# A change to a kernel

A Trainium2 kernel in raw Bass. Each change is traced through the code before it is run; then its result is given, and at the end why.

## The inputs

The reference program's inputs, by name, type and shape:

~~~text
L0_attn_inputs: float32 [32, 256, 128]
L0_attn_Wq: float32 [128, 64]
L0_attn_Wk: float32 [128, 64]
L0_attn_Wg1: float32 [128, 16]
L0_attn_Wg2: float32 [16, 64]
L0_attn_Wv: float32 [128, 128]
L0_attn_Wg: float32 [128, 128]
L0_attn_bg: float32 [128]
L0_attn_Wo: float32 [128, 128]
L0_ffn_gate_w: float32 [8, 128]
L0_ffn_w1: float32 [8, 128, 512]
L0_ffn_w2: float32 [8, 512, 128]
~~~

## The kernel

This version passes the check below. Parts that the changes do not touch are left out, as marked.

~~~python
from contextlib import ExitStack
import concourse.bass as bass
import numpy as np
from concourse import mybir
F32 = mybir.dt.float32
F32R = mybir.dt.float32r
BF16 = mybir.dt.bfloat16
I32 = mybir.dt.int32
U32 = mybir.dt.uint32
ALU = mybir.AluOpType
ACT = mybir.ActivationFunctionType
AX = mybir.AxisListType
P = 128
D = 128
H, DK, DV = 16, 4, 8
HK = H * DK
NB, L = 32, 256
TOKENS = NB * L
E, F = 8, 512
# ... lines 20 to 22 left out
UNIT = 512
TL = UNIT // P
UNITS = TOKENS // UNIT
XB = 4
G = 4
TS = 256
ST = TS // P
TILES = (2 * TOKENS - E) // TS + E
REGION = TOKENS + TS
RB = 4
DUMP = E * REGION
ROW = D + 3
F_DEST, F_EXPERT, F_DIFF = D, D + 1, D + 2
NOWHERE = 1.0e6
CG = 4
TT = TOKENS // P
GROUPS = TT // CG
RC = 8
class Step:
    def __init__(self, i, c, m=2):
        self.i, self.c, self.m = i, c, m
    def __add__(self, k):
        return Step(self.i, self.c + k, self.m)
    def __sub__(self, k):
        return Step(self.i, self.c - k, self.m)
    @property
    def n(self):
        return self.i * self.m + self.c
    def of(self, k):
        return self.c % k
    def turns(self, k):
        return self.i * (self.m // k) + self.c // k
    @property
    def par(self):
        return self.of(2)
    @property
    def half(self):
        return self.turns(2)
def wait(eng, sem, value):
    if isinstance(value, int) and value <= 0:
        return
    eng.wait_ge(sem, value)
def steps(eng, first, loop_from, loop_to, last, m, body):
    loop_to -= (loop_to - loop_from) % m
    for s in range(first, loop_from):
        body(Step(s // m, s % m, m), s)
    with eng.Fori(loop_from // m, loop_to // m) as i:
        for c in range(m):
            body(Step(i, c, m), None)
    for s in range(loop_to, last + 1):
# ... lines 73 to 80 stand in the diff
            return ctx.enter_context(nc.sbuf_tensor(name, shape, dt))
        def sb_twice(name, rounded, shape):
            with nc.sbuf_tensor(name, shape, F32) as first:
                pass
            return first, sb(rounded, shape, F32R)
        def sem(name):
            return ctx.enter_context(nc.semaphore(name))
        rows = nc.dram_tensor("expert_rows", (DUMP + TS, ROW), F32).ap()
        ybuf = nc.dram_tensor("expert_out", (2 * TOKENS, D), F32).ap()
# ... lines 90 to 106 stand in the diff
        tri_b = sb("tri_b", [P, 2, P], BF16)
        WK, WQ, WG, WD, WV = range(5)
        wx = sb("wx", [P, WV + G, P])
        wxp = sb("wxp", [P, 2, WV + G, P], F32R)
        wg1t = sb("wg1t", [16, P])
        wg2 = sb("wg2", [16, HK])
        eps = sb("eps", [P, 2])
# ... lines 114 to 120 stand in the diff
        soft = sb("soft", [P, UNIT])
        dec = sb("dec", [P, 2, UNIT])
        kv = sb("kv", [P, G, UNIT])
        state, state_r = sb_twice("state", "state_r", [P, 2, G, UNIT])
        gate = sb("gate", [P, 2, UNIT])
        osq = sb("osq", [P, UNIT])
# ... lines 127 to 129 left out
        on = sb("on", [P, 2, UNIT])
        go = sb("go", [P, UNIT])
        st6 = sb("st6", [P, TL, 6])
        mv = sb("mv", [P, TL, 2])
# ... lines 134 to 142 stand in the diff
        mask = sb("mask", [P, 2, TL + 1, E], BF16)
        sbase = sb("sbase", [P, TL, E])
# ... lines 145 to 151 stand in the diff
        padi = sb("padi", [P, E], I32)
        cnti = sb("cnti", [P, E], I32)
        cnts = sb("cnts", [P, E], I32)
# ... lines 155 to 173 left out
        y0 = state[:].rearrange("p u g (t d) -> p (u g) t d", d=D)
        y1 = w1s[:].rearrange("p r (t d) -> p r t d", d=D)
        cs6 = sb("cs6", [P, CG, 6])
# ... lines 177 to 180 left out
        const_in = sem("const_in")
        expert_in = sem("expert_in")
        dump_in = sem("dump_in")
        x_in = [sem(f"x_in{k}") for k in range(XB)]
        setup_pool = sem("setup_pool")
        setup_dve, late_dve = sem("setup_dve"), sem("late_dve")
# ... lines 187 to 193 stand in the diff
            sem(s) for s in ("abs_sb", "sexp_sb", "sln_sb", "lsd_sb", "dec_sb", "gate_sb"))
        kv_sb, scan_sb, qst_sb = sem("kv_sb"), sem("scan_sb"), sem("qst_sb")
        o_ps, osq_sb, hss_sb, hln_sb, hrs_sb, on_sb = (
            sem(s) for s in ("o_ps", "osq_sb", "hss_sb", "hln_sb", "hrs_sb", "on_sb"))
        on_t, go_sb, wo_ps = sem("on_t"), sem("go_sb"), sem("wo_ps")
# ... lines 199 to 205 stand in the diff
        scattered = [sem("scattered0"), sem("scattered1")]
        cnt_ps, tchain, pad_sb, table_sb, padded = (
            sem(s) for s in ("cnt_ps", "tchain", "pad_sb", "table_sb", "padded"))
        rows_in = [sem(f"rows_in{k}") for k in range(RB)]
        bx_ps, bx_sb, bw_sb = sem("bx_ps"), sem("bx_sb"), sem("bw_sb")
        h_ps, h_sb, yo_ps, yo_sb = (sem(s) for s in ("h_ps", "h_sb", "yo_ps", "yo_sb"))
        fth_sb, fchain, field_read = sem("fth_sb"), sem("fchain"), sem("field_read")
        returned = [sem(f"returned{k}") for k in range(RB)]
        y_in = [sem(f"y_in{k}") for k in range(RC)]
        ya_ps, yr_sb, cchain, cln_sb, crs_sb, csh_sb, co_sb, cl_sb = (
            sem(s) for s in ("ya_ps", "yr_sb", "cchain", "cln_sb", "crs_sb", "csh_sb", "co_sb", "cl_sb"))
# ... lines 217 to 223 stand in the diff
            eng.sem_inc(pool_passed if eng is nc.gpsimd else dve_passed, 1)
        @block.sync
        def _(sp):
            def load_x(s, k):
# ... lines 228 to 235 stand in the diff
            for k in range(1, XB):
                load_x(Step(0, k, XB), k)
            sp.dma_start(w1s[:], w1.rearrange("e d f -> d e f")).then_inc(expert_in, 16)
            for e in range(E):
                sp.dma_start(w2s[:, e], w2[e].rearrange("(t p) d -> p t d", p=P)).then_inc(expert_in, 16)
            sp.wait_ge(setup_pool, 4)
            sp.dma_start(rows[DUMP:DUMP + TS, :].rearrange("(p t) d -> p t d", p=P), padrow[:]).then_inc(dump_in, 16)
            steps(sp, XB, XB, UNITS, UNITS - 1, XB, load_x)
            sp.wait_ge(pad_sb, 1)
# ... lines 245 to 262 left out
            for r, q in enumerate(returned):
                sp.wait_ge(q, len(range(r, TILES, RB)) * ST * 16)
            yv = ybuf.rearrange("(c p t) d -> c p (t d)", c=2, p=P)
            def load_y(s):
                if s < GROUPS:
                    wait(sp, ya_ps if s > RC else yr_sb, max(s - RC, 1) if s >= RC else 0)
                    for c, buf in enumerate((y0, y1)):
                        sp.dma_start(buf[:, s % RC].rearrange("p t d -> p (t d)"),
                                     yv[c, :, s * CG * D:(s + 1) * CG * D]).then_inc(y_in[s % RC], 16)
# ... lines 272 to 278 stand in the diff
                load_y(s + RC)
                store(s)
            sp.wait_ge(stored, GROUPS * 16)
        @block.gpsimd
        def _(pool):
            nc.gpsimd.memset(padrow[:, :, 0:D], 0.0).then_inc(setup_pool, 1)
            nc.gpsimd.memset(padrow[:, :, F_DIFF:ROW], 0.0).then_inc(setup_pool, 1)
            nc.gpsimd.memset(padrow[:, :, F_DEST:F_DEST + 1], NOWHERE).then_inc(setup_pool, 1)
# ... lines 287 to 310 stand in the diff
                s = s - 2
                pool.wait_ge(yo_sb, (s.n + 1) * ST)
                settle(pool)
                for t in range(ST):
                    pool.indirect_dma_start(
                        out=ybuf, out_offset=bass.IndirectOffsetOnAxis(ap=fdst[:, s.of(RB), t:t + 1], axis=0),
                        in_=yo[:, s.of(RB), t, :], in_offset=None, bounds_check=2 * TOKENS - 1,
# ... lines 318 to 324 stand in the diff
        @block.scalar
        def _(act):
            nc.scalar.preload_act_table_set("natural_log_exp_and_others")
# ... lines 328 to 336 stand in the diff
                act.wait_ge(d_ps, s.n + 1)
                wait(act, dec_sb, s.n)
                nc.scalar.activation(soft[:], dbank, ACT.Abs).then_inc(abs_sb, 1)
            def softplus(s, k):
# ... lines 341 to 343 left out
                nc.scalar.activation(soft[:], soft[:], ACT.Exp, scale=-1.0).then_inc(sexp_sb, 1)
                act.wait_ge(sexp_sb, s.n + 1)
                nc.scalar.activation(soft[:], soft[:], ACT.Ln, bias=1.0).then_inc(sln_sb, 1)
# ... lines 347 to 380 left out
            def head_root(s, k):
                if has(k, 0, UNITS):
                    act.wait_ge(hss_sb, s.n + 1)
                    wait(act, on_sb, s.n)
                    root(hss[:], hln[:], hrs[:], eps[:, 1:2], hln_sb, hrs_sb, s.n)
            def layer_root(s, k):
                if has(k, 0, UNITS):
                    act.wait_ge(lchain, (s.n + 1) * 8)
                    wait(act, y_sb, s.n * TL)
                    root(mv[:, :, 1], lln[:], lrs[:], eps[:, 0:1], lln_sb, lrs_sb, s.n)
            def layer_apply(s, k):
# ... lines 392 to 442 stand in the diff
                if k == UNITS:
                    split_lead()
                softplus(s + 1, kn)
                layer_root(s - 1, k1)
            steps(act, *SA, body)
# ... lines 448 to 457 left out
            def weigh(s, k):
# ... lines 459 to 464 left out
                for t in range(ST):
                    nc.scalar.activation(yo[:, s.of(RB), t, :], ps[:, 5 + s.par, t * D:(t + 1) * D], ACT.Copy,
                                         scale=fw[:, s.of(RB), t:t + 1]).then_inc(yo_sb, 1)
# ... lines 468 to 479 left out
            def final_root(s):
                if s < GROUPS:
                    act.wait_ge(cchain, (s + 1) * (2 * CG))
                    wait(act, cl_sb, s - 1)
                    root(cmv[:, s % 2, :, 1], cln[:], crs[:, s % 2], eps[:, 0:1], cln_sb, crs_sb, s)
            def final_apply(s):
                if not 0 <= s < GROUPS:
# ... lines 487 to 493 stand in the diff
                final_root(s)
                final_apply(s - 1)
        @block.tensor
        def _(pe):
            pe.wait_ge(const_in, 16 * len(CONSTS))
            def turn(bank, src, tiles, done):
# ... lines 500 to 510 stand in the diff
                    if done is k_ps and m == 2:
                        pe.wait_ge(xrest_sb, s.n + 1)
                    mm = nc.tensor.matmul(bank, wxp[:, a, w, :], xt[:, s.par, b], start=(m == 0), stop=(m == 2))
                mm.then_inc(done, 1)
            def keys(s, k):
                if has(k, 0, UNITS):
                    pe.wait_ge(xt_sb, s.n + 1)
                    wait(pe, kv_sb, s.n * G)
# ... lines 519 to 531 left out
            def values(s, k, g):
                if has(k, 0, UNITS):
                    free = (k_sb, lsd_sb, q_sb, kv_sb)[g]
                    pe.wait_ge(free, s.n * G + 1 if g == 3 else s.n + 1)
                    project(s, vbank[g], WV + g, v_ps)
            def heads(s, k):
                if not has(k, 0, UNITS):
# ... lines 539 to 544 stand in the diff
                                              cen[:, g, :], start=(g == 0), stop=(g == G - 1))
                mm.then_inc(o_ps, 1)
# ... lines 547 to 587 stand in the diff
                    nc.tensor.matmul(pbank[:, t * E:], tri_b[:, 1, :], m[:, 0:(TL - t) * E],
                                     start=False, stop=False)
                for t in range(TL):
                    mm = nc.tensor.matmul(pbank[:, t * E:(t + 1) * E], tri_b[:, 1, :], m[:, TL * E:],
                                          start=False, stop=(t == TL - 1))
                mm.then_inc(pos_ps, 1)
# ... lines 594 to 620 stand in the diff
            steps(pe, 0, XB, UNITS - 2, UNITS + 1, XB, body)
            pe.wait_ge(carry_sb, UNITS + 1)
            nc.tensor.matmul(obank[:, 0:E], tri_b[:, 1, :], mask[:, UNITS % 2, TL, :], start=True, stop=True
                             ).then_inc(cnt_ps, 1)
            def turn_rows(s, k):
                if has(k, 0, TILES):
                    pe.wait_ge(rows_in[s.of(RB)], (s.turns(RB) + 1) * 16)
                    wait(pe, bx_sb, (s.n - 1) * 2)
                    turn(ps[:, 4 + 3 * s.par, :], lambda t: xl[:, s.of(RB), t, 0:D], ST, bx_ps)
            def hidden(s, k):
# ... lines 631 to 635 left out
                for f in range(FT):
                    for m, (a, b) in enumerate(PARTS):
                        mm = nc.tensor.matmul(ps[:, 2 * s.par + f // 2, (f % 2) * TS:(f % 2 + 1) * TS],
# ... lines 639 to 642 left out
            def outputs(s, k):
# ... lines 644 to 648 left out
                for t in range(ST):
                    for f in range(FT):
                        mm = nc.tensor.matmul(
# ... lines 652 to 657 left out
            def bodyb(s, k):
                k1, k2, kn = (None,) * 3 if k is None else (k - 1, k - 2, k + 1)
# ... lines 660 to 673 left out
        def _(dve):
# ... lines 675 to 690 left out
            dve.wait_ge(setup_dve, 7 + G)
            v.tensor_tensor(wxp[:, 1, 0:WV], wx[:, 0:WV], wxp[:, 0, 0:WV].bitcast(F32), ALU.subtract
                            ).then_inc(setup_dve, 1)
            def log_sigmoid_d(s, k):
                if has(k, 0, UNITS):
                    dve.wait_ge(sln_sb, s.n + 1)
                    v.scalar_tensor_tensor(out=soft[:], in0=dbank, scalar=0.0, in1=soft[:], op0=ALU.min,
                                           op1=ALU.subtract).then_inc(lsd_sb, 1)
# ... lines 699 to 705 stand in the diff
                    dve.wait_ge(w1hi_sb, n + 1)
                    v.tensor_tensor(w1lo[:, e:e + 2, :], w1s[:, e:e + 2, :], w1hi[:, e:e + 2, :].bitcast(F32),
                                    ALU.subtract).then_inc(w1lo_sb, 1)
            def keys_values(s, k, g):
                if has(k, 0, UNITS):
                    if g == 0:
                        dve.wait_ge(k_sb, s.n + 1)
                    dve.wait_ge(v_ps, s.n * G + g + 1)
                    wait(dve, scan_sb, (s.n - 1) * G + g + 1)
                    v.tensor_tensor(kv[:, g], vbank[g], ks[:, s.par], ALU.mult).then_inc(kv_sb, 1)
# ... lines 716 to 735 left out
            def head_apply(s, k):
                if has(k, 0, UNITS):
                    dve.wait_ge(hrs_sb, s.n + 1)
                    wait(dve, on_t, s.n - 1)
                    v.scalar_tensor_tensor(out=on[:, s.par].rearrange("p (h e) -> p h e", e=DV),
                                           in0=obank.rearrange("p (h e) -> p h e", e=DV), scalar=DV ** 0.5,
                                           in1=hrs[:].unsqueeze(2).to_broadcast([P, TL * H, DV]),
                                           op0=ALU.mult, op1=ALU.mult).then_inc(on_sb, 1)
            def apply_gate(s, k):
                if has(k, 0, UNITS):
                    dve.wait_ge(on_t, s.n + 1)
                    dve.wait_ge(gate_sb, s.n + 1)
                    wait(dve, wo_ps, s.n)
                    v.tensor_tensor(go[:], tbank, gate[:, s.par], ALU.mult).then_inc(go_sb, 1)
            def layer_stats(s, k):
                if not has(k, 0, UNITS):
# ... lines 752 to 758 stand in the diff
                    v.bn_aggr(mv[:, t, :], st6[:, t, :]).then_inc(lchain, 1)
            def layer_shift(s, k):
                if has(k, 0, UNITS):
                    dve.wait_ge(lrs_sb, s.n + 1)
                    wait(dve, y_sb, s.n * TL)
                    v.scalar_tensor_tensor(out=lsh[:], in0=mv[:, :, 0], scalar=-1.0, in1=lrs[:],
                                           op0=ALU.mult, op1=ALU.mult).then_inc(lsh_sb, 1)
# ... lines 766 to 775 stand in the diff
                dve.wait_ge(rchain, s.n * 9 + TL)
# ... lines 777 to 786 stand in the diff
                dve.wait_ge(rchain, s.n * 9 + 8)
# ... lines 788 to 793 stand in the diff
                dve.wait_ge(rchain, (s.n + 1) * 9)
                v.tensor_tensor(mask[:, s.par, 0:TL], oneh[:, :, 0, :], oneh[:, :, 1, :], ALU.add).then_inc(mask_sb, 1)
            def mask_sums(s, k):
                if not has(k, 0, UNITS):
                    return
                dve.wait_ge(mask_sb, s.n + 1)
                dve.wait_ge(carry_sb, s.n + 1)
                wait(dve, pos_ps, s.n)
                with nc.allow_low_precision(reason="counts up to TT are exact"):
                    v.tensor_reduce(mask[:, 1 - s.par, TL, :], mask[:, s.par].rearrange("p t e -> p e t"), AX.X,
                                    ALU.add).then_inc(carry_sb, 1)
            def slots(s, k):
                if not has(k, 0, UNITS):
                    return
                dve.wait_ge(pos_ps, s.n + 1)
                v.tensor_tensor(sbase[:], pbank.rearrange("p (t e) -> p t e", e=E),
                                iota_e[:, 1:2, :].to_broadcast([P, TL, E]), ALU.add).then_inc(schain, 1)
                dve.wait_ge(schain, s.n * 2 + 1)
                v.tensor_tensor(sprod[:], oneh[:], sbase[:].unsqueeze(2).to_broadcast([P, TL, 2, E]), ALU.mult
                                ).then_inc(schain, 1)
                dve.wait_ge(schain, s.n * 2 + 2)
                if k is None or k >= 2:
                    dve.wait_ge(scattered[s.par], s.half * (TL * 2 * 16))
# ... lines 817 to 859 stand in the diff
                n[0] += 1
                ins.then_inc(tchain, 1)
                dve.wait_ge(tchain, n[0])
            def over_t(a):
                return a.unsqueeze(1).to_broadcast([P, TILES, E])
            def over_e(a):
                return a.unsqueeze(2).to_broadcast([P, TILES, E])
            dve.wait_ge(cnt_ps, 1)
            v.tensor_tensor(padi[:], obank[:, 0:E], iota_e[:, 1, :], ALU.add).then_inc(pad_sb, 1)
            link(v.tensor_scalar(cnti[:], obank[:, 0:E], float(TS - 1), None, ALU.add))
            link(v.tensor_scalar(cnts[:], cnti[:], TS.bit_length() - 1, None, ALU.arith_shift_right))
            link(v.tensor_copy(ntf[:], cnts[:]))
            link(v.tensor_tensor_scan(tend[:], iota_e[:, 2, :], ntf[:], 0.0, ALU.mult, ALU.add))
            link(v.scalar_tensor_tensor(out=tstep[:], in0=ntf[:], scalar=-float(TS), in1=iota_e[:, 3, :],
                                        op0=ALU.mult, op1=ALU.add))
            link(v.tensor_tensor(tge[:], over_e(iot[:]), over_t(tend[:]), ALU.is_ge))
            link(v.tensor_tensor(tgs[:], tge[:], over_t(tstep[:]), ALU.mult))
            v.tensor_reduce(texp[:], tge[:], AX.X, ALU.add).then_inc(tchain, 1)
# ... lines 878 to 881 left out
            v.tensor_scalar(row_i[:], trow[:], float(DUMP), None, ALU.min).then_inc(table_sb, 1)
# ... lines 883 to 922 left out
            def bodyb(s, k):
                kn = None if k is None else k + 1
                split_rows(s + 1, kn)
                copy_weights(s + 1, kn)
                fields(s, k)
            steps(dve, *SB, bodyb)
# ... lines 929 to 943 stand in the diff
                dve.wait_ge(yr_sb, s + 1)
# ... lines 945 to 951 stand in the diff
                dve.wait_ge(cchain, s * (2 * CG) + CG)
                wait(dve, csh_sb, s - 1)
                settle(dve)
                for t in range(CG):
                    v.bn_aggr(cmv[:, s % 2, t, :], cs6[:, t, :]).then_inc(cchain, 1)
            def final_shift(s):
# ... lines 958 to 960 left out
                wait(dve, co_sb, (s - 1) * (CG - 1))
                wait(dve, cl_sb, s - 1)
                v.scalar_tensor_tensor(out=csh[:, s % 2], in0=cmv[:, s % 2, :, 0], scalar=-1.0, in1=crs[:, s % 2],
                                       op0=ALU.mult, op1=ALU.mult).then_inc(csh_sb, 1)
# ... lines 965 to 969 left out
_OUT = (P, TT, D)
def kernel(L0_attn_inputs, L0_attn_Wq, L0_attn_Wk, L0_attn_Wg1, L0_attn_Wg2, L0_attn_Wv, L0_attn_Wg, L0_attn_bg,
           L0_attn_Wo, L0_ffn_gate_w, L0_ffn_w1, L0_ffn_w2):
    import concourse.bacc as _bacc
# ... lines 974 to 980 stand in the diff
    }
    head_of_row = np.tile(np.repeat(np.arange(H), DK), 2)
    j_of_row = np.repeat(np.arange(2), HK)
    head_of_col, dv_of_col = np.repeat(np.arange(H), DV), np.tile(np.arange(DV), H)
    same_head = head_of_row[:, None, None] == head_of_col[None, None, :]
    same_dv = (2 * np.arange(G)[None, :, None] + j_of_row[:, None, None]) == dv_of_col[None, None, :]
    center = (same_head * (same_dv - 1.0 / DV)).astype(f32)
    triangle = np.stack([np.triu(np.ones((P, P), f32), 1), np.ones((P, P), f32)], 1)
    steps_ = np.where(np.arange(E) < E - 1, REGION, 2 * DUMP)
    numbers = np.broadcast_to(np.stack([np.arange(E), np.arange(E) * REGION, np.ones(E), steps_]).astype(f32),
                              (P, 4, E))
    def beside(widths, *parts):
        parts = [np.asarray(a).reshape(P, n) for a, n in zip(parts, widths.values(), strict=True)]
        return np.ascontiguousarray(np.concatenate(parts, 1))
# ... lines 995 to 1003 stand in the diff
    out = nc.dram_tensor("out", _OUT, F32, kind="ExternalOutput").ap()
    build(nc, out=out, **aps)
    r = _run(nc, [arrays], core_ids=[0])
    return r.results[0]["out"].transpose(1, 0, 2).reshape(np.asarray(L0_attn_inputs).shape)
~~~

## The check

Each version is built for the chip and then run in the instruction-level simulator with its race detector on. The run must end, and the outputs must be finite and agree with the reference within bounds. A version can fail by a data race, a semaphore race, a deadlock, NaN or inf, wrong values, a read of memory that it has not written, or a refusal by the build. The simulator fills memory that was never written with NaN and refuses most reads of bytes that still belong to an earlier tile. The race detector takes semaphore waits and drains, with what follows from them, as order. Queue order serves between TensorE's matmuls and transposes, except in the row-tile case below; on another engine it does not order a compute instruction's write after an earlier compute instruction's read, whatever the distance. It also counts as data races, when nothing orders them, two engines on one PSUM bank and 32-partition quadrant, reads included; two matmuls from different row tiles of one tiling mode into one bank and quadrant; and two Pool instructions in which different Q7 cores both read or both write the same 16 partitions, the cores being counted from each operand's start partition. A wait on an engine's compute instruction covers its earlier compute instructions. Most reads of SBUF or PSUM bytes last written under another tensor's name are refused, padding included.

## Change 1, to the kernel above

~~~diff
--- before.py
+++ after.py
@@ -73,8 +73,9 @@
         body(Step(s // m, s % m, m), s)
 def has(s, k, count):
     return s is None or 0 <= s - k < count
-SETUP = {"ident": P, "Wg1": 16, "Wv": D, "bg": 1}
-OTHERS = {"center": G * P, "tri": 2 * P, "numbers": 4 * E, "Wo": D, "gate_w": E}
+DE = D + E
+SETUP = {"ident": P, "gate_w": E, "Wg1": 16, "Wv": D, "bg": 1}
+OTHERS = {"center": G * P, "tri": 2 * P, "numbers": 4 * E, "WoT": D, "Wo": D, "Wo_gate": E}
 def build(nc, x, projections, setup, others, Wg2, w1, w2, out):
     with ExitStack() as ctx:
         def sb(name, shape, dt=F32):
@@ -90,17 +91,20 @@
         ps = ctx.enter_context(nc.psum_tensor("ps", [P, 8, 512], F32))
         kbank, dbank, zbank, qbank = (ps[:, b, :] for b in range(4))
         vbank = (kbank, dbank, qbank, kbank)
-        tbank, obank, wbank = ps[:, 4, :], ps[:, 5, :], ps[:, 6, :]
-        lbank = ps[:, 7, 0:TL * E]
-        pbank = ps[:, 7, 64:64 + TL * E]
+        tbank, obank = ps[:, 4, :], ps[:, 5, :]
+        wrows = [ps[:, 6 + t // 2, t % 2 * DE:(t % 2 + 1) * DE] for t in range(TL)]
+        wbank, lbank = [w[:, 0:D] for w in wrows], [w[:, D:DE] for w in wrows]
+        pbank = obank[:, 0:TL * E]
         def columns(name, widths):
             whole, parts, at = sb(name, [P, sum(widths.values())]), [], 0
             for width in widths.values():
                 parts.append(whole[:, at:at + width])
                 at += width
             return whole, parts
-        setup_c, (idn, wg1, wv_c, bgc) = columns("setup_c", SETUP)
-        others_c, (cen, tri_f, iota_e, wo, gw) = columns("others_c", OTHERS)
+        setup_c, (idn, gw, wg1, wv_c, bgc) = columns("setup_c", SETUP)
+        others_c, (cen, tri_f, iota_e, wot, wo, wogw) = columns("others_c", OTHERS)
+        idn_gw = setup_c[:, 0:DE]
+        wo_wogw = others_c[:, sum(OTHERS.values()) - DE:]
         wv = wv_c.rearrange("p (g j h) -> p g j h", g=G, j=2)
         cen = cen.rearrange("p (g d) -> p g d", g=G)
         iota_e = iota_e.rearrange("p (n e) -> p n e", e=E)
@@ -114,7 +118,7 @@
         w1s, w1lo = sb_twice("w1s", "w1lo", [P, E, F])
         w1hi = sb("w1hi", [P, E, F], F32R)
         w2s = sb("w2s", [P, E, FT, D])
-        xs = sb("xs", [P, XB, TL, D])
+        xs = sb("xs", [P, XB, UNIT])
         xt = sb("xt", [P, 2, 2, UNIT], F32R)
         ks = sb("ks", [P, 2, UNIT])
         qs = sb("qs", [P, 2, UNIT])
@@ -134,9 +138,8 @@
         lln = sb("lln", [P, TL])
         lrs = sb("lrs", [P, TL])
         lsh = sb("lsh", [P, TL])
-        ys = sb("ys", [P, 2, TL, ROW])
-        yres = sb("yres", [P, TT, D])
-        yt = sb("yt", [P, UNIT])
+        yres = sb("yres", [P, TT, ROW])
+        diff = sb("diff", [P, TL])
         m8 = sb("m8", [P, TL, 8])
         i8 = sb("i8", [P, TL, 8], U32)
         oneh = sb("oneh", [P, TL, 2, E])
@@ -145,7 +148,6 @@
         sprod = sb("sprod", [P, TL, 2, E])
         slot = sb("slot", [P, 2, TL * 2], I32)
         dest_i = sb("dest_i", [P, TT], I32)
-        dest = sb("dest", [P, TT])
         padrow = sb("padrow", [P, ST, ROW])
         iot_i = sb("iot_i", [P, TILES], I32)
         iot = sb("iot", [P, TILES])
@@ -187,7 +189,7 @@
         pool_passed, dve_passed = sem("pool_passed"), sem("dve_passed")
         wg1t_ps = sem("wg1t_ps")
         wdec_ps = sem("wdec_ps")
-        xt_ps, xt_sb, xrest_sb = sem("xt_ps"), sem("xt_sb"), sem("xrest_sb")
+        xt_sb, xrest_sb = sem("xt_sb"), sem("xrest_sb")
         k_ps, d_ps, q_ps, z_ps, v_ps = (sem(s) for s in ("k_ps", "d_ps", "q_ps", "z_ps", "v_ps"))
         k_sb, q_sb = sem("k_sb"), sem("q_sb")
         abs_sb, sexp_sb, sln_sb, lsd_sb, dec_sb, gate_sb = (
@@ -199,7 +201,8 @@
         lchain, lln_sb, lrs_sb, lsh_sb, y_sb = (
             sem(s) for s in ("lchain", "lln_sb", "lrs_sb", "lsh_sb", "y_sb"))
         w1hi_sb, w1lo_sb = sem("w1hi_sb"), sem("w1lo_sb")
-        y_t, yt_sb, lg_ps, yres_sb = sem("y_t"), sem("yt_sb"), sem("lg_ps"), sem("yres_sb")
+        gw_ps, gw_sb, wogw_ps, diff_sb = (
+            sem(s) for s in ("gw_ps", "gw_sb", "wogw_ps", "diff_sb"))
         rchain, mask_sb = sem("rchain"), sem("mask_sb")
         carry_sb, pos_ps, schain, slot_sb, field_sb, ef_sb, dest_sb = (
             sem(s) for s in ("carry_sb", "pos_ps", "schain", "slot_sb", "field_sb", "ef_sb", "dest_sb"))
@@ -217,7 +220,7 @@
         ysum_sb, stored = sem("ysum_sb"), sem("stored")
         CONSTS = [(setup_c[:], setup), (wg2[:], Wg2), (wx[:, WK:WG + 1, :], projections), (others_c[:], others)]
         SET_UP = 8 + G
-        SA = (0, 4, UNITS - 2, UNITS + 1, 2)
+        SA = (0, XB, UNITS - 2, UNITS + 1, XB)
         SB = (0, 4, TILES - 1, TILES + 1, RB)
         block = ctx.enter_context(nc.Block())
         def settle(eng):
@@ -228,8 +231,7 @@
                 if not has(k, 0, UNITS):
                     return
                 wait(sp, wo_ps, s.n - XB + 1)
-                sp.dma_start(xs[:, s.of(XB)], x[bass.ds(s.n, 1)].rearrange("u p t d -> (u p) t d")
-                             ).then_inc(x_in[s.of(XB)], 16)
+                sp.dma_start(xs[:, s.of(XB)], x[bass.ds(s.n, 1)].rearrange("u p n -> (u p) n")).then_inc(x_in[s.of(XB)], 16)
             load_x(Step(0, 0, XB), 0)
             for dst, src in CONSTS:
                 sp.dma_start(dst, src).then_inc(const_in, 16)
@@ -272,7 +274,7 @@
             def store(s):
                 sp.wait_ge(co_sb, (s + 1) * (CG - 1))
                 sp.wait_ge(cl_sb, s + 1)
-                sp.dma_start(out[:, s * CG:(s + 1) * CG, :], yres[:, s * CG:(s + 1) * CG, :]).then_inc(stored, 16)
+                sp.dma_start(out[:, s * CG:(s + 1) * CG, :], yres[:, s * CG:(s + 1) * CG, 0:D]).then_inc(stored, 16)
             for s in range(RC):
                 load_y(s)
             for s in range(GROUPS):
@@ -287,24 +289,21 @@
             nc.gpsimd.memset(padrow[:, :, F_EXPERT:F_EXPERT + 1], -1.0).then_inc(setup_pool, 1)
             nc.gpsimd.iota(iot_i[:], [[1, TILES]], base=0, channel_multiplier=0).then_inc(setup_pool, 1)
             nc.gpsimd.iota(dest_i[:], [[1, TT]], base=TOKENS // 2, channel_multiplier=TT).then_inc(setup_pool, 1)
-            def scatter(s, k):
-                if not has(k, 0, UNITS):
-                    return
-                pool.wait_ge(y_sb, (s.n + 1) * TL)
-                pool.wait_ge(field_sb, s.n + 1)
-                pool.wait_ge(ef_sb, s.n + 1)
-                pool.wait_ge(dest_sb, s.n + 1)
-                pool.wait_ge(slot_sb, s.n + 1)
+            def scatter(s):
+                pool.wait_ge(y_sb, (s + 1) * TL)
+                pool.wait_ge(field_sb, s + 1)
+                pool.wait_ge(ef_sb, s + 1)
+                pool.wait_ge(dest_sb, 1)
+                pool.wait_ge(slot_sb, s + 1)
                 settle(pool)
                 for t in range(TL):
                     for c in range(2):
                         m = 2 * t + c
                         pool.indirect_dma_start(
-                            out=rows, out_offset=bass.IndirectOffsetOnAxis(ap=slot[:, s.par, m:m + 1], axis=0),
-                            in_=ys[:, s.par, t, :], in_offset=None).then_inc(scattered[s.par], 16)
-            def body(s, k):
-                scatter(s - 2, None if k is None else k - 2)
-            steps(pool, *SA, body)
+                            out=rows, out_offset=bass.IndirectOffsetOnAxis(ap=slot[:, s % 2, m:m + 1], axis=0),
+                            in_=yres[:, s * TL + t, :], in_offset=None).then_inc(scattered[s % 2], 16)
+            for s in range(UNITS):
+                scatter(s)
             def give_back(s, k):
                 if not has(k, 2, TILES):
                     return
@@ -318,7 +317,7 @@
                         oob_is_err=False).then_inc(returned[s.of(RB)], 16)
             steps(pool, *SB, give_back)
             for s in range(GROUPS):
-                last = yres[:, s * CG + CG - 1, :]
+                last = yres[:, s * CG + CG - 1, 0:D]
                 pool.wait_ge(csh_sb, s + 1)
                 nc.gpsimd.tensor_scalar(last, last, crs[:, s % 2, CG - 1:CG], csh[:, s % 2, CG - 1:CG],
                                         ALU.mult, ALU.add).then_inc(cl_sb, 1)
@@ -328,9 +327,9 @@
             act.wait_ge(const_in, 16 * len(CONSTS))
             def copy_xt(s, k):
                 if has(k, 0, UNITS):
-                    act.wait_ge(xt_ps, s.n + 1)
+                    act.wait_ge(x_in[s.of(XB)], (s.turns(XB) + 1) * 16)
                     wait(act, v_ps, (s.n - 1) * G)
-                    nc.scalar.activation(xt[:, s.par, 0], tbank, ACT.Copy).then_inc(xt_sb, 1)
+                    nc.scalar.activation(xt[:, s.par, 0], xs[:, s.of(XB)], ACT.Copy).then_inc(xt_sb, 1)
             def softplus_in(s, k):
                 if not has(k, 0, UNITS):
                     return
@@ -392,51 +391,33 @@
                 if not has(k, 0, UNITS):
                     return
                 act.wait_ge(lsh_sb, s.n + 1)
-                if k is None or k >= 2:
-                    act.wait_ge(scattered[s.par], s.half * (TL * 2 * 16))
-                    act.wait_ge(yres_sb, s.n - 1)
-                    act.wait_ge(y_t, s.n - 1)
                 for t in range(TL):
-                    nc.scalar.activation(ys[:, s.par, t, 0:D], wbank[:, t * D:(t + 1) * D], ACT.Identity,
-                                         bias=lsh[:, t:t + 1], scale=lrs[:, t:t + 1]).then_inc(y_sb, 1)
+                    nc.scalar.activation(yres[:, bass.ds(s.n * TL + t, 1), 0:D].rearrange("p a d -> p (a d)"),
+                                         wbank[t], ACT.Identity, bias=lsh[:, t:t + 1], scale=lrs[:, t:t + 1]
+                                         ).then_inc(y_sb, 1)
             def split_lead():
                 act.wait_ge(expert_in, 16 * (1 + E))
                 for e in range(0, E, 2):
                     nc.scalar.activation(w1hi[:, e:e + 2, :], w1s[:, e:e + 2, :], ACT.Copy).then_inc(w1hi_sb, 1)
-            def copy_yt(s, k):
-                if has(k, 0, UNITS):
-                    act.wait_ge(y_t, s.n + 1)
-                    wait(act, lg_ps, s.n)
-                    nc.scalar.activation(yt[:], tbank, ACT.Copy).then_inc(yt_sb, 1)
-            def keep_y(s, k):
-                if has(k, 0, UNITS):
-                    act.wait_ge(y_sb, (s.n + 1) * TL)
-                    nc.scalar.activation(yres[:, bass.ds(s.n * TL, TL), :], ys[:, s.par, :, 0:D],
-                                         ACT.Copy).then_inc(yres_sb, 1)
             def row_fields(s, k):
                 if not has(k, 0, UNITS):
                     return
                 act.wait_ge(rchain, s.n * 9 + 8)
-                if k is None or k >= 2:
-                    act.wait_ge(scattered[s.par], s.half * (TL * 2 * 16))
-                nc.scalar.activation(ys[:, s.par, :, F_DEST], dest[:, bass.ds(s.n * TL, TL)], ACT.Copy
-                                     ).then_inc(dest_sb, 1)
-                nc.scalar.activation(ys[:, s.par, :, F_EXPERT], i8[:, :, 0], ACT.Copy).then_inc(ef_sb, 1)
-            copy_xt(Step(0, 0), 0)
+                nc.scalar.activation(yres[:, bass.ds(s.n * TL, TL), F_EXPERT], i8[:, :, 0], ACT.Copy
+                                     ).then_inc(ef_sb, 1)
+            copy_xt(Step(0, 0, XB), 0)
             act.wait_ge(setup_dve, SET_UP)
             for stage in (copy_k, softplus_in, copy_q, softplus):
-                stage(Step(0, 0), 0)
+                stage(Step(0, 0, XB), 0)
             def body(s, k):
                 k1, k2, kn = (None,) * 3 if k is None else (k - 1, k - 2, k + 1)
                 decay_exp(s, k)
                 layer_apply(s - 2, k2)
                 square(s - 1, k1)
-                copy_yt(s - 2, k2)
                 head_root(s - 1, k1)
                 copy_xt(s + 1, kn)
                 gates(s, k)
                 copy_k(s + 1, kn)
-                keep_y(s - 2, k2)
                 softplus_in(s + 1, kn)
                 copy_q(s + 1, kn)
                 row_fields(s - 2, k2)
@@ -487,7 +468,7 @@
                     return
                 act.wait_ge(csh_sb, s + 1)
                 for t in range(CG - 1):
-                    row = yres[:, s * CG + t, :]
+                    row = yres[:, s * CG + t, 0:D]
                     nc.scalar.activation(row, row, ACT.Identity, bias=csh[:, s % 2, t:t + 1],
                                          scale=crs[:, s % 2, t:t + 1]).then_inc(co_sb, 1)
             for s in range(GROUPS + 1):
@@ -500,11 +481,6 @@
                 for t in range(tiles):
                     mm = nc.tensor.transpose(bank[:, t * P:(t + 1) * P], src(t), idn)
                 mm.then_inc(done, 1)
-            def turn_x(s, k):
-                if has(k, 0, UNITS):
-                    pe.wait_ge(x_in[s.of(XB)], (s.turns(XB) + 1) * 16)
-                    wait(pe, yt_sb, s.n - 2)
-                    turn(tbank, lambda t: xs[:, s.of(XB), t, :], TL, xt_ps)
             PARTS = ((0, 0), (1, 0), (0, 1))
             def project(s, bank, w, done):
                 for m, (a, b) in enumerate(PARTS):
@@ -539,6 +515,8 @@
                     return
                 pe.wait_ge(qst_sb, (s.n + 1) * G)
                 wait(pe, on_sb, s.n)
+                if k is None or k >= 2:
+                    pe.wait_ge(schain, (s.n - 2) * 2 + 1)
                 for t in range(TL):
                     for g in range(G):
                         mm = nc.tensor.matmul(obank[:, t * P:(t + 1) * P], state[:, s.par, g, t * P:(t + 1) * P],
@@ -547,41 +525,29 @@
             def turn_o(s, k):
                 if has(k, 0, UNITS):
                     pe.wait_ge(on_sb, s.n + 1)
-                    wait(pe, yt_sb, s.n)
-                    wait(pe, xrest_sb, s.n + 3 if k is None else min(s.n + 3, UNITS))
+                    wait(pe, go_sb, s.n)
                     turn(tbank, lambda t: on[:, s.par, t * P:(t + 1) * P], TL, on_t)
             def residual(s, k):
                 if has(k, 0, UNITS):
                     wait(pe, y_sb, s.n * TL)
-                    nc.tensor.matmul(wbank, idn, xs[:, s.of(XB)].rearrange("p t d -> p (t d)"),
-                                     start=True, stop=False)
+                    wait(pe, rchain, s.n * 9)
+                    for t in range(TL):
+                        nc.tensor.matmul(wrows[t], xs[:, s.of(XB), t * P:(t + 1) * P], idn_gw,
+                                         start=(t % 2 == 0), stop=False, skip_group_check=True)
             def project_o(s, k):
                 if not has(k, 0, UNITS):
                     return
                 pe.wait_ge(go_sb, s.n + 1)
                 for t in range(TL):
-                    mm = nc.tensor.matmul(wbank[:, t * P:(t + 1) * P], go[:, t * P:(t + 1) * P], wo,
-                                          start=False, stop=(t == TL - 1))
+                    mm = nc.tensor.matmul(wrows[t], go[:, t * P:(t + 1) * P], wo_wogw,
+                                          start=False, stop=(t % 2 == 1), skip_group_check=True)
                 mm.then_inc(wo_ps, 1)
-            def turn_y(s, k):
-                if has(k, 0, UNITS):
-                    pe.wait_ge(y_sb, (s.n + 1) * TL)
-                    pe.wait_ge(go_sb, s.n + 1)
-                    turn(tbank, lambda t: ys[:, s.par, t, 0:D], TL, y_t)
-            def logits(s, k):
-                if not has(k, 0, UNITS):
-                    return
-                pe.wait_ge(yt_sb, s.n + 1)
-                wait(pe, schain, s.n * 2)
-                for t in range(TL):
-                    mm = nc.tensor.matmul(lbank[:, t * E:(t + 1) * E], yt[:, t * P:(t + 1) * P], gw,
-                                          start=True, stop=True)
-                mm.then_inc(lg_ps, 1)
             def positions(s, k):
                 if not has(k, 0, UNITS):
                     return
                 pe.wait_ge(mask_sb, s.n + 1)
                 wait(pe, carry_sb, s.n + 1)
+                pe.wait_ge(on_sb, s.n + 2 if k is None else min(s.n + 2, UNITS))
                 m = mask[:, s.par].rearrange("p t e -> p (t e)")
                 nc.tensor.matmul(pbank, tri_b[:, 0, :], m[:, 0:TL * E], start=True, stop=False)
                 for t in range(1, TL):
@@ -594,27 +560,27 @@
             nc.tensor.transpose(tbank[0:16, 0:P], wg1, idn).then_inc(wg1t_ps, 1)
             pe.wait_ge(setup_dve, 1)
             nc.tensor.matmul(obank[:, 0:HK], wg1t[:], wg2[:], start=True, stop=True).then_inc(wdec_ps, 1)
-            turn_x(Step(0, 0, XB), 0)
+            nc.tensor.matmul(ps[:, 6, 0:E], tri_f[:, P:2 * P], gw, start=True, stop=True).then_inc(gw_ps, 1)
             pe.wait_ge(setup_dve, SET_UP)
             for stage in (keys, decays, gate_inputs, queries):
                 stage(Step(0, 0, XB), 0)
             pe.wait_ge(setup_dve, SET_UP + 1)
             values(Step(0, 0, XB), 0, 0)
+            pe.wait_ge(gw_sb, 1)
+            nc.tensor.matmul(ps[:, 7, 0:E], wot, gw, start=True, stop=True).then_inc(wogw_ps, 1)
+            pe.wait_ge(gw_sb, 2)
             def body(s, k):
                 k1, k2, kn = (None,) * 3 if k is None else (k - 1, k - 2, k + 1)
                 values(s, k, 1)
-                turn_y(s - 2, k2)
                 values(s, k, 2)
                 values(s, k, 3)
-                turn_x(s + 1, kn)
-                logits(s - 2, k2)
-                residual(s - 1, k1)
                 keys(s + 1, kn)
                 turn_o(s - 1, k1)
+                positions(s - 2, k2)
                 decays(s + 1, kn)
                 gate_inputs(s + 1, kn)
                 queries(s + 1, kn)
-                positions(s - 2, k2)
+                residual(s - 1, k1)
                 project_o(s - 1, k1)
                 values(s + 1, kn, 0)
                 heads(s, k)
@@ -699,7 +665,7 @@
             def split_x(s, k):
                 if has(k, 0, UNITS):
                     dve.wait_ge(xt_sb, s.n + 1)
-                    v.tensor_tensor(xt[:, s.par, 1], tbank, xt[:, s.par, 0].bitcast(F32), ALU.subtract
+                    v.tensor_tensor(xt[:, s.par, 1], xs[:, s.of(XB)], xt[:, s.par, 0].bitcast(F32), ALU.subtract
                                     ).then_inc(xrest_sb, 1)
             def split_rest():
                 for n, e in enumerate(range(0, E, 2)):
@@ -752,7 +718,7 @@
                     return
                 dve.wait_ge(wo_ps, s.n + 1)
                 for t in range(TL):
-                    v.bn_stats(st6[:, t, :], wbank[:, t * D:(t + 1) * D]).then_inc(lchain, 1)
+                    v.bn_stats(st6[:, t, :], wbank[t]).then_inc(lchain, 1)
                 dve.wait_ge(lchain, s.n * 8 + TL)
                 settle(dve)
                 for t in range(TL):
@@ -766,10 +732,11 @@
             def top_logits(s, k):
                 if not has(k, 0, UNITS):
                     return
-                dve.wait_ge(lg_ps, s.n + 1)
+                dve.wait_ge(wo_ps, s.n + 1)
+                wait(dve, diff_sb, s.n)
                 settle(dve)
                 for t in range(TL):
-                    v.max(m8[:, t, :], lbank[:, t * E:(t + 1) * E]).then_inc(rchain, 1)
+                    v.max(m8[:, t, :], lbank[t]).then_inc(rchain, 1)
             def top_experts(s, k):
                 if not has(k, 0, UNITS):
                     return
@@ -777,10 +744,8 @@
                 wait(dve, ef_sb, s.n)
                 settle(dve)
                 for t in range(TL):
-                    v.max_index(i8[:, t, :], m8[:, t, :], lbank[:, t * E:(t + 1) * E]).then_inc(rchain, 1)
-                if k is None or k >= 2:
-                    dve.wait_ge(scattered[s.par], s.half * (TL * 2 * 16))
-                v.tensor_tensor(ys[:, s.par, :, F_DIFF], m8[:, :, 1], m8[:, :, 0], ALU.subtract).then_inc(field_sb, 1)
+                    v.max_index(i8[:, t, :], m8[:, t, :], lbank[t]).then_inc(rchain, 1)
+                v.tensor_tensor(diff[:], m8[:, :, 1], m8[:, :, 0], ALU.subtract).then_inc(diff_sb, 1)
             def one_hots(s, k):
                 if not has(k, 0, UNITS):
                     return
@@ -788,6 +753,12 @@
                 v.tensor_tensor(oneh[:], iota_e[:, 0:1, :].unsqueeze(1).to_broadcast([P, TL, 2, E]),
                                 i8[:, :, 0:2].unsqueeze(3).to_broadcast([P, TL, 2, E]),
                                 ALU.is_equal).then_inc(rchain, 1)
+            def row_diff(s, k):
+                if has(k, 0, UNITS):
+                    dve.wait_ge(diff_sb, s.n + 1)
+                    dve.wait_ge(lrs_sb, s.n + 1)
+                    v.tensor_tensor(yres[:, bass.ds(s.n * TL, TL), F_DIFF], diff[:], lrs[:], ALU.mult
+                                    ).then_inc(field_sb, 1)
             def masks(s, k):
                 if not has(k, 0, UNITS):
                     return
@@ -817,43 +788,49 @@
                 with nc.allow_low_precision(reason="whole numbers"):
                     v.tensor_reduce(slot[:, s.par], sprod[:].rearrange("p t c e -> p (t c) e"), AX.X, ALU.add
                                     ).then_inc(slot_sb, 1)
-            split_x(Step(0, 0), 0)
+            split_x(Step(0, 0, XB), 0)
+            dve.wait_ge(gw_ps, 1)
+            v.scalar_tensor_tensor(out=gw, in0=ps[:, 6, 0:E], scalar=-1.0 / D, in1=gw, op0=ALU.mult, op1=ALU.add
+                                   ).then_inc(gw_sb, 1)
             v.tensor_tensor(wxp[:, 1, WV:], wx[:, WV:], wxp[:, 0, WV:].bitcast(F32), ALU.subtract
                             ).then_inc(setup_dve, 1)
             v.memset(mask[:, 0, TL, :], 0.0).then_inc(carry_sb, 1)
             v.tensor_copy(tri_b[:].rearrange("p a q -> p (a q)"), tri_f).then_inc(late_dve, 1)
             dve.wait_ge(setup_pool, 6)
             v.tensor_copy(iot[:], iot_i[:]).then_inc(late_dve, 1)
-            v.tensor_copy(dest[:], dest_i[:]).then_inc(late_dve, 1)
+            v.tensor_copy(yres[:, :, F_DEST], dest_i[:]).then_inc(dest_sb, 1)
+            dve.wait_ge(wogw_ps, 1)
+            v.tensor_copy(wogw, ps[:, 7, 0:E]).then_inc(gw_sb, 1)
             def body(s, k):
                 k1, k2, kn = (None,) * 3 if k is None else (k - 1, k - 2, k + 1)
                 log_sigmoid_d(s, k)
                 layer_shift(s - 2, k2)
                 keys_values(s, k, 0)
                 scan(s, k, 0)
+                one_hots(s - 2, k2)
                 keys_values(s, k, 1)
                 product(s, k, 0)
                 head_sum(s - 1, k1)
                 keys_values(s, k, 2)
                 scan(s, k, 1)
                 keys_values(s, k, 3)
+                row_diff(s - 2, k2)
                 product(s, k, 1)
                 split_x(s + 1, kn)
                 if k == UNITS + 1:
                     split_rest()
-                top_logits(s - 2, k2)
+                masks(s - 2, k2)
                 head_apply(s - 1, k1)
-                top_experts(s - 2, k2)
                 scan(s, k, 2)
-                one_hots(s - 2, k2)
+                mask_sums(s - 2, k2)
                 product(s, k, 2)
                 scan(s, k, 3)
-                masks(s - 2, k2)
                 apply_gate(s - 1, k1)
+                slots(s - 2, k2)
                 product(s, k, 3)
-                mask_sums(s - 2, k2)
-                slots(s - 2, k2)
                 layer_stats(s - 1, k1)
+                top_logits(s - 1, k1)
+                top_experts(s - 1, k1)
             steps(dve, *SA, body)
             n = [0]
             def link(ins):
@@ -929,15 +906,15 @@
             def final_add(s):
                 if s >= GROUPS:
                     return
-                group = yres[:, s * CG:(s + 1) * CG, :].rearrange("p t d -> p (t d)")
+                group = yres[:, s * CG:(s + 1) * CG, 0:D]
                 if s == 0:
                     dve.wait_ge(y_in[0], 32)
                     v.tensor_tensor(y0[:, 0], y0[:, 0], y1[:, 0], ALU.add).then_inc(ysum_sb, 1)
                     dve.wait_ge(ysum_sb, 1)
-                    v.tensor_tensor(group, group, y0[:, 0].rearrange("p t d -> p (t d)"), ALU.add).then_inc(yr_sb, 1)
+                    v.tensor_tensor(group, group, y0[:, 0], ALU.add).then_inc(yr_sb, 1)
                 else:
                     dve.wait_ge(ya_ps, s)
-                    v.tensor_tensor(group, ps[:, s % 4, :], group, ALU.add).then_inc(yr_sb, 1)
+                    v.tensor_tensor(group, ps[:, s % 4, :].rearrange("p (t d) -> p t d", d=D), group, ALU.add).then_inc(yr_sb, 1)
             def final_stats(s):
                 if not 0 <= s < GROUPS:
                     return
@@ -945,7 +922,7 @@
                 wait(dve, cchain, s * (2 * CG))
                 settle(dve)
                 for t in range(CG):
-                    v.bn_stats(cs6[:, t, :], yres[:, s * CG + t, :]).then_inc(cchain, 1)
+                    v.bn_stats(cs6[:, t, :], yres[:, s * CG + t, 0:D]).then_inc(cchain, 1)
             def final_aggr(s):
                 if not 0 <= s < GROUPS:
                     return
@@ -974,7 +951,7 @@
     from concourse.bass_utils import run_bass_kernel_spmd as _run
     f32 = np.float32
     arrays = {
-        "x": np.ascontiguousarray(np.asarray(L0_attn_inputs).reshape(UNITS, TL, P, D).transpose(0, 2, 1, 3)),
+        "x": np.ascontiguousarray(np.asarray(L0_attn_inputs).reshape(UNITS, UNIT, D).transpose(0, 2, 1)),
         "Wg2": np.ascontiguousarray(L0_attn_Wg2),
         "w1": np.ascontiguousarray(L0_ffn_w1),
         "w2": np.ascontiguousarray(L0_ffn_w2),
@@ -995,9 +972,9 @@
     Wk, Wq = np.asarray(L0_attn_Wk), np.asarray(L0_attn_Wq)
     arrays["projections"] = np.ascontiguousarray(np.stack(
         [np.concatenate([Wk, Wk], 1), np.concatenate([Wq, Wq], 1), np.asarray(L0_attn_Wg)], 1))
-    arrays["setup"] = beside(SETUP, np.eye(P, dtype=f32), L0_attn_Wg1,
+    arrays["setup"] = beside(SETUP, np.eye(P, dtype=f32), np.asarray(L0_ffn_gate_w).T, L0_attn_Wg1,
                              np.asarray(L0_attn_Wv).reshape(D, H, G, 2).transpose(0, 2, 3, 1), L0_attn_bg)
-    arrays["others"] = beside(OTHERS, center, triangle, numbers, L0_attn_Wo, np.asarray(L0_ffn_gate_w).T)
+    arrays["others"] = beside(OTHERS, center, triangle, numbers, np.asarray(L0_attn_Wo).T, L0_attn_Wo, np.zeros((P, E), f32))
     nc = _bacc.Bacc("TRN2", target_bir_lowering=False, num_devices=1)
     aps = {n: nc.dram_tensor(n, a.shape, mybir.dt.from_np(a.dtype), kind="ExternalInput").ap()
            for n, a in arrays.items()}
~~~

### Trace

1. The diff, hunk by hunk.
 - SETUP/OTHERS: gate_w moves beside ident; WoT and Wo_gate are added.
 - PSUM: `wrows` takes columns 0:136 and 136:272 of banks 6 and 7; `pbank` moves from bank 7 into `obank` (bank 5).
 - SBUF: xs becomes [P, XB, UNIT]; ys, yt and dest go; yres becomes [P, TT, 131]; diff is new.
 - Semaphores: xt_ps, y_t, yt_sb, lg_ps and yres_sb go; gw_ps, gw_sb, wogw_ps and diff_sb come. SA now has m = 4.
 - Queues: load_x and store change views; Pool scatter is unrolled and reads yres; ACT copies xt from xs and applies straight into yres.
 - PE: turn_x, turn_y and logits go; heads gets a schain wait, positions an on_sb wait, and residual and project_o are 136 columns wide.
 - DVE: split_x reads xs, row_diff is new, and top_logits/top_experts move one unit earlier. The final stage uses yres 0:D.
 - Host: x is transposed, and the packed constants follow.

2. Algebra. `wrows[t]` receives `xs_chunk.T @ [I | gw]` plus `go.T @ [Wo | Wo_gate]`. gw becomes gw minus its column mean: a ones matmul into bank 6, then `scalar=-1.0 / D`. Wo_gate is `wot.T @ gw`, which is Wo·gw. The layer norm subtracts the mean and scales by lrs > 0, so the top two are unchanged, and `diff*lrs` restores the difference. x as (UNITS, D, UNIT) puts token t*128+p in column t*128+p, as the old transpose did. SETUP starts with ident and gate_w, and OTHERS ends in Wo and Wo_gate, so both 136-column views are contiguous and in the right order. The values hold.

3. Accumulation bits. Does the second group in a bank lose its sum? t=0 has start=True and clears bank 6; t=1 has start=False, finds its bits clear and overwrites. project_o then accumulates with start=False. The Trainium skill's PSUM page gives exactly this idiom for disjoint columns: `first_mm` only on the first matmul of the bank and quadrant. `start=(t % 2 == 0)` closes it.

4. Setup order. gw is read by the ones matmul, then rewritten after `dve.wait_ge(gw_ps, 1)`. PE waits gw_sb 1 before the wot matmul (bank 7). DVE waits wogw_ps before copying to wogw, and PE waits gw_sb 2 before the body. DVE's gw_ps wait needs only the ones matmul, which PE issues before its SET_UP wait. The setup_dve increment that takes the count to SET_UP+1 follows the gw rewrite and does not depend on wogw. setup_pool 6 is four memsets plus two iotas. No cycle.
 late_dve drops from three increments to two. No printed line waits on it, and the unprinted ones cannot be judged.

5. xs reuse. load_x(4) waits wo_ps 1, that is project_o(0). That follows residual(0) and keys(0) on PE, and keys waited on xrest_sb, hence on split_x(0) and copy_xt(0). All three readers are covered. For xt, copy_xt(s+1) waits v_ps s*4, so every value matmul of s-1 is done. Closed.

6. Banks 6 and 7. layer_stats(u), top_logits(u) and top_experts(u) run on DVE in body u+1. layer_apply(u) on ACT waits lsh_sb, and layer_shift(u) is issued in body u+2, later on the same engine, so the wait covers the earlier DVE reads. residual(u+1) waits y_sb (u+1)*4 and rchain (u+1)*9. With u=0 that is 9: four max, four max_index, one one_hots. No overlap between engines.

7. Does diff or lrs get overwritten under row_diff? row_diff(s-2) reads diff in body s, and top_experts(s-1) writes it later in that body. Queue order alone is not enough on DVE. Between them, mask_sums(s-2) waits mask_sb, incremented by masks(s-2), which follows row_diff; that wait covers the read. lrs is rewritten by layer_root(s-1), which waits lchain s*8 from layer_stats(s-1), also after row_diff. At s=2, s=9 and s=17 the order is the same; at 17 there is no further write. Closed.

8. yres. Row writes no longer share a buffer, so the removed scattered waits in layer_apply and row_fields lose their reason. Pool waits y_sb, field_sb, ef_sb, dest_sb 1 and slot_sb before each DMA, so all 131 columns are written. slot is still two-deep: slots(u) waits scattered[u%2] at (u//2)*128. For m = 4, `half` of Step(i,c)-2 is 2i+(c-2)//2, which equals n//2. SBUF shrinks overall.

9. obank in the steady state. Its users are now heads, square, head_apply, positions and slots. In PE body s, positions(s-2) waits on_sb s, so head_apply(s-1) and the square before it have finished. heads(s) then waits schain (s-2)*2+1, the first slots(s-2) instruction, which is the only reader of pbank. At s=2 that is schain 1; at s=9, 15; at the last heads, s=15, it is 27, slots(13). The loop is ordered.

10. obank after the loop. A further writer uses it:
 `pe.wait_ge(carry_sb, UNITS + 1)`
 `nc.tensor.matmul(obank[:, 0:E], tri_b[:, 1, :], mask[:, UNITS % 2, TL, :], start=True, stop=True`
 UNITS is 16, so carry_sb 17 is the initial memset plus mask_sums(0) to mask_sums(15). Does that cover slots(15)? In DVE body 17 the order is `mask_sums(s - 2, k2)`, then apply_gate (nothing at 17), then `slots(s - 2, k2)`. mask_sums(15) therefore comes before slots(15), and a wait on it covers only earlier instructions.

11. Can another wait save it? In PE body 17, positions(15) is issued; after it, decays, gate_inputs, queries, residual(16), project_o(16), values(18) and heads(17) all fail `has`. So the new schain wait in heads never runs for slots(14) or slots(15). slots(14) lies in DVE body 16, before mask_sums(15), and is covered. slots(15) is not: it starts with
 `v.tensor_tensor(sbase[:], pbank.rearrange("p (t e) -> p t e", e=E),`
 after only pos_ps 16. pos_ps orders positions(15) before that read; it does not order the read before the cnt matmul. mask_sums(15) needs pos_ps 15, already met, so it may finish even before positions(15).

12. Effect. pbank is `obank[:, 0:32]` and the matmul writes `obank[:, 0:8]`: shared bytes, bank 5, all quadrants, PE write against DVE read. With pbank in bank 7 the count matmul did not meet this read. The PSUM page of the Trainium skill makes any such pair in one bank and quadrant a collision that the hardware does not arbitrate. start=True also overwrites the first position columns, so slots may be wrong too, but the missing order exists on every schedule.

13. Remaining places. In final_add, group and y0[:,0] are both [P,4,128]. `yres[:, bass.ds(...,1), 0:D].rearrange("p a d -> p (a d)")` merges a size-one dimension; whether the builder accepts it is not shown, and nothing printed speaks against it. The WAR of final_add against the scatter DMAs runs through y_in, returned and the row loads, whose scattered waits lie in unprinted lines.

14. Weighing. The certain fault is in steps 10 to 12: the read of pbank by slots(15) and the count matmul into the same bank are unordered. Wrong values would be a consequence on some schedules, and a builder refusal or a late_dve hang is only conceivable. The forecast is a data race on PSUM bank 5 at the end of the first phase.

Verdict before the run: it fails with a data race (chance of passing: 6 in 100).

### Result

The version failed with a data race.

~~~text
PsumBankConflict: PSUM bank conflict (core 0): DVE READ(ps) and the earlier PE WRITE(ps) both use PSUM bank 5, partitions 0-31, and nothing orders them: the earlier instruction is PE instruction #965 and engine DVE is only synchronized with PE instructions through #964.
Prior Instruction I-3319 :  PE Matmult wait:S[carry_sb]>=17 out=[dt.float32@ps_set+2560:[[4096, 128], [1, 8]]] in=[dt.bfloat16@mask_set+32:[[80, 128], [1, 8]], dt.bfloat16@tri_b_set+128:[[256, 128], [1, 128]]] start_tensor_calc=True stop_tensor_calc=True tile_size=(128, 128) tile_position=(0, 0)  update:S[cnt_ps]++1
Current Instruction I-5491 : DVE TensorTensor wait:S[pos_ps]>=16 out=[dt.float32@sbase_set:[[32, 128], [1, 32]]] in=[dt.float32@ps_set+2560:[[4096, 128], [1, 32]], dt.float32@others_c_set+776:[[1064, 128], [0, 4], [1, 8]]] op=AluOpType.add  update:S[schain]++1
~~~

## Trying a fix

Steps 10 to 12 found this fault: PE instruction #965 is the count matmul behind `carry_sb` 17, and the DVE read behind `pos_ps` 16 is the first instruction of `slots(15)`. A repair can make PE wait for that read, `schain` 15 * 2 + 1 = 31.

~~~diff
--- before.py
+++ after.py
@@ -587,4 +587,5 @@
             steps(pe, 0, XB, UNITS - 2, UNITS + 1, XB, body)
             pe.wait_ge(carry_sb, UNITS + 1)
+            pe.wait_ge(schain, (UNITS - 1) * 2 + 1)
             nc.tensor.matmul(obank[:, 0:E], tri_b[:, 1, :], mask[:, UNITS % 2, TL, :], start=True, stop=True
                              ).then_inc(cnt_ps, 1)
~~~

Count 31 of `schain` comes from the `sbase` add of `slots(15)`, so the last read of `pbank` ends before the count matmul. That add needs `positions(15)`, issued earlier on PE, and the earlier `slots` need only scatters that Pool issues without the count, so no cycle arises. No space is added. The remaining risk is a hidden fault in the final phase or in left-out lines, such as a `yres` order; a pass is much likelier. Chance of passing: 87 in 100.

The patched version passed the check.

The run confirms that `schain` 31 orders the last `pbank` read before the count matmul; the patched version was not run on a chip. The patch cures the fault and gives up only the count's overlap with that read; `carry_sb` 17 is now implied. The forecast's "need only scatters" is false: the earlier `slots` also wait on `pos_ps`, from `positions` issued earlier on PE.

## Why change 1 failed

A semaphore wait that counts a compute instruction's increment covers that instruction, that engine's earlier compute instructions and what those had waited for, but nothing later on that engine; PE and DVE on one PSUM bank and quadrant need an order between them, and such a wait gives one. Before the change, `pbank` stood in bank 7, so the count matmul in bank 5 never met its last read.

A chip is exposed too (not run): by the collision rule named in step 12, and an early count overwrites position columns 0 to 7.

The trace in hindsight. The forecast was right, by the reported cause. Steps 10 and 11 decided it and hold. Step 12's bank and columns also hold: `pbank` is 4*8 = 32 columns of bank 5, and the count takes 8 of them.

Two doubts rested on left-out lines or builder behaviour: late_dve in step 4 and the `rearrange` with a size-one dimension in step 13. The patched version keeps both, so neither stops the build or hangs the simulator. The order of `final_add` behind the scatter, also step 13, passes the race detector there. The trace named no second certain fault.

To carry over. When a PSUM view moves into a bank that has other users, check also the accesses after the loop, reads included: each that another engine makes in the same quadrant must be ordered after the last read of the moved view, since waits inside the loop may have stopped running in its final trips.
